# A change to a kernel

A Trainium2 kernel in raw Bass. Each change is traced through the code before it is run; then its result is given, and at the end why.

## The inputs

The reference program's inputs, by name, type and shape:

~~~text
L0_attn_x: float32 [1, 8192, 512]
L0_attn_wq: float32 [512, 512]
L0_attn_bq: float32 [512]
L0_attn_wk: float32 [512, 512]
L0_attn_bk: float32 [512]
L0_attn_wv: float32 [512, 512]
L0_attn_bv: float32 [512]
L0_attn_wbeta: float32 [512, 16]
L0_attn_bbeta: float32 [16]
L0_attn_wo: float32 [512, 512]
L0_attn_bo: float32 [512]
L0_attn_w1: float32 [512, 2048]
L0_attn_b1: float32 [2048]
L0_attn_w2: float32 [2048, 512]
L0_attn_b2: float32 [512]
L0_attn_ln1_scale: float32 [512]
L0_attn_ln2_scale: float32 [512]
L0_ffn_Win: float32 [512, 64]
L0_ffn_bin_: float32 [64]
L0_ffn_W1: float32 [64, 16]
L0_ffn_b1: float32 [64, 16]
L0_ffn_W2: float32 [64, 16]
L0_ffn_b2: float32 [64]
L0_ffn_Wout: float32 [64, 512]
L0_ffn_bout: float32 [512]
~~~

## The kernel

This version passes the check below. Parts that the changes do not touch are left out, as marked.

~~~python
import itertools
from contextlib import ExitStack
import concourse.bass as bass
import concourse.mybir as mybir
import numpy as np
F32 = mybir.dt.float32
F32R = mybir.dt.float32r
ALU = mybir.AluOpType
ACT = mybir.ActivationFunctionType
AX = mybir.AxisListType
P = 128
D = 512
NF = D // P
HEADS, HD = 16, 32
GROUPS = HEADS // 4
DFF = 2048
NM = DFF // P
TOK = 512
NB = TOK // P
SUP = 1024
CH = 32
NC = SUP // CH
NU = GROUPS * NC
TC = TOK // CH
TU = GROUPS * TC
P1, V1, K1, Q1, KT1 = range(5)
B2, P2, V2, K2, Q2 = range(5)
WIDE = 3 * CH
LN_EPS, RMS_EPS, NORM_EPS = 1e-5, 1e-6, 1e-6
SHORT = {"allow_slow_non_contiguous": True}
C_ID, C_GM, C_BD, C_EYE, C_POW, C_END = 0, 128, 192, 196, 228, 244
# ... lines 32 to 45 left out
    def __init__(self, sem):
        self.sem, self.count, self.work, self.waited = sem, 0, [], {}
    def do(self, issue, *waits):
        self.wait(*waits)
        self.count += 1
        self.work.append(("do", issue, None))
        return self.sem, self.count
    def wait(self, *waits):
        for w in waits:
            if w is None:
                continue
            if isinstance(w, list):
                self.wait(*w)
                continue
            sem, value = w
            if self.waited.get(id(sem), 0) < value:
                self.waited[id(sem)] = value
                self.work.append(("wait", sem, value))
    def dma(self, box, out, src, *waits, **kw):
        self.wait(*waits)
        box.count += 16
        self.work.append(("dma", (out, src, kw), box.sem))
        return box.sem, box.count
    def run(self, eng):
        for kind, what, arg in self.work:
            if kind == "wait":
                eng.wait_ge(what, arg)
            elif kind == "do":
                what(eng).then_inc(self.sem, 1)
            else:
                out, src, kw = what
                eng.dma_start(out, src, **kw).then_inc(arg, 16)
class Box:
    def __init__(self, sem):
        self.sem, self.count = sem, 0
def macaron(nc, a, consts, out, x1_d, z_d, heads_d, beta_d, lt_d):
    T = a["L0_attn_x"].shape[1]
    NT, NS = T // TOK, T // SUP
# ... lines 84 to 88 left out
    with top:
        def sem(name):
            return top.enter_context(nc.semaphore(name))
        def box(name):
            return Box(sem(name))
        pe, act, dve, pool, sp = (Lane(sem(f"s_{n}")) for n in ("pe", "act", "dve", "pool", "sp"))
        lanes = (pe, act, dve, pool, sp)
        def sbuf(stack, name, shape, dt=F32):
            return stack.enter_context(nc.sbuf_tensor(name, shape, dt))
        bank = [top.enter_context(nc.psum_tensor(f"bank{i}", [P, 512], F32)) for i in range(8)]
# ... lines 99 to 138 left out
            def ag(e):
                for b in range(NB):
                    r = e.bn_aggr(mv[:, b, :], stats[:, b, :])
                return r
# ... lines 143 to 148 left out
        def apply_norm(dst, src, rs, nm, got, freed):
            return [act.do(lambda e, b=b: e.activation(dst[:, b, :], src[:, b, :], ACT.Identity,
                                                       bias=nm[:, b:b + 1], scale=rs[:, b:b + 1]),
                           got, freed) for b in range(NB)]
        def apply_norm_block(dst, src, rs, nm, b, got, freed):
            return act.do(lambda e: e.activation(dst[:, b, :], src[:, b, :], ACT.Identity, bias=nm[:, b:b + 1],
                                                 scale=rs[:, b:b + 1]), got, freed)
        def turn(src, f, bk, got):
            def go(e):
                for b in range(NB):
                    r = e.transpose(bank[bk][:, b * P:(b + 1) * P], src[:, b, f * P:(f + 1) * P], ident)
                return r
            return pe.do(go, got, par, bank_read[bk])
        def hidden(xT, got, bk, relu, g, g_free, R, key, pace=2):
            def mm(e):
                for f in range(NF):
                    r = e.matmul(bank[bk][:, :], win[:, f, :], xT[:, f, :], start=f == 0, stop=f == NF - 1)
                return r
# ... lines 167 to 184 left out
        def ffn_out(g, got, buf, base, banks):
            done = []
            for b in range(NB):
                bk = banks[b % len(banks)]
                m = pe.do(lambda e, b=b, bk=bk: e.matmul(bank[bk][:, :], g[:, b * P:(b + 1) * P], wout[:, :],
                                                         start=True, stop=True), got, bank_read[bk])
                t = dve.do(lambda e, b=b, bk=bk: e.tensor_tensor(buf[:, b, :], bank[bk][:, :], buf[:, b, :],
                                                                 ALU.add), m, base)
                bank_read[bk] = t
                done.append(t)
            return done, m
        def add_row(buf, rowt, got):
            return [pool.do(lambda e, b=b: e.tensor_tensor(buf[:, b, :], buf[:, b, :], rowt[:, :], ALU.add),
                            got) for b in range(NB)]
        def load_split(pieces, stage, d_stage):
            ends = []
            free = [None] * len(stage)
            for i, (src, hi, lo) in enumerate(pieces):
                j = i % len(stage)
                s = stage[j]
                t = sp.dma(d_stage[j], s, src, free[j])
                th = act.do(lambda e, s=s, hi=hi: e.activation(hi, s, ACT.Copy), t)
                tl = dve.do(lambda e, s=s, hi=hi, lo=lo: e.tensor_tensor(lo, s, hi, ALU.subtract), th)
                free[j] = tl
                ends.append([th, tl])
            return ends
        def product(e, o, lhs, rhs, first, last):
            e.matmul(o, lhs[0], rhs[0], start=first, stop=False)
            e.matmul(o, lhs[0], rhs[1], start=False, stop=False)
            return e.matmul(o, lhs[1], rhs[0], start=False, stop=last)
        def flat(v):
            return v.rearrange("p u j -> p (u j)")
        def bd_build(lane, dst, src, n, *waits):
            return lane.do(lambda e: e.tensor_tensor(
                dst, src.unsqueeze(2).broadcast_to([P, n, 4, CH]),
                bdmask.unsqueeze(1).unsqueeze(3).broadcast_to([P, n, 4, CH]), ALU.mult), *waits)
        def bd_build_act(lane, dst, src, n, *waits):
            def go(e):
                for h in range(4):
                    r = e.activation(dst[:, :, h, :], src, ACT.Copy, scale=bdmask[:, h:h + 1])
                return r
            return lane.do(go, *waits)
        def barrier():
            now = [(ln.sem, ln.count) for ln in (pe, act, dve, pool) if ln.count]
            for ln in lanes:
                ln.wait(now)
        kinds = ("v", "q", "k")
        def projections():
            with ExitStack() as st:
# ... lines 234 to 276 left out
                X = [sbuf(st, f"X{i}", [P, NB, D]) for i in range(2)]
                Y = [sbuf(st, f"Y{i}", [P, NB, D]) for i in range(2)]
# ... lines 279 to 296 left out
                def front(t):
                    i = t % 2
                    got = sp.dma(d_x[i], X[i][:, :, :], x_v[t], x1_stored[i])
                    yield
                    tn = yield from layernorm(X[i], stats[0], mv[0], rs[0], nm[0], got, T1.get(("xn", t - 1)))
                    xn, xb = [], []
                    for b in range(NB):
                        xn += [apply_norm_block(Y[i], X[i], rs[0], nm[0], b, tn, T1.get(("hturn", t - 2)))]
                        xb += [dve.do(lambda e, b=b: e.tensor_tensor(X[i][:, b, :], X[i][:, b, :], boutb[:, :],
                                                                     ALU.add), xn[-1], half_b)]
                        T1["xn", t], T1["xb", t] = xn, xb
                        yield
                turn_banks = itertools.cycle((3, 4, 5))
                def turn_x(t, f):
                    i, bk = t % 2, next(turn_banks)
                    T1["xturn", t] = m = turn(Y[i], f, bk, T1["xn", t])
                    T1["xT", t] = bank_read[bk] = act.do(
                        lambda e: e.activation(xT[:, f, :], bank[bk][:, :], ACT.Copy), m, T1.get(("win", t - 1)))
                def s2(t):
                    return hidden(xT, T1["xT", t], next(turn_banks), relu, g[t % 2], T1.get(("wout", t - 2)), T1, t)
# ... lines 317 to 338 left out
                def turn_h(t, f):
                    hi, lo = hT
                    bk, free = next(turn_banks), T1.get(("proj", t - 1))
                    T1["hturn", t] = m = turn(Y[t % 2], f, bk, T1["h", t])
                    th = act.do(lambda e: e.activation(hi[:, f, :], bank[bk][:, :], ACT.Copy,
                                                       scale=ln1[:, f:f + 1]), m, free, tw)
                    T1["hT", t, f] = bank_read[bk] = dve.do(lambda e: e.scalar_tensor_tensor(
                        lo[:, f, :], bank[bk][:, :], ln1[:, f:f + 1], hi[:, f, :], ALU.mult, ALU.subtract),
                        m, th, free)
                def units(g4):
                    return slice(g4 * TC, (g4 + 1) * TC)
# ... lines 350 to 386 left out
                def store(t, kind, slot, g4, got):
                    u = units(g4)
                    stored[kind, g4] = sp.dma(d_hb[kind, g4], heads_d[t, :, slot, u, :], hb[:, slot, u, :], got)
                def prepare(t, g4):
                    u = units(g4)
                    K = hb[:, K1, u, :]
# ... lines 393 to 416 left out
                def spread(t, g4):
                    finish(prep[t, g4])
                    for u in range(g4 * TC, (g4 + 1) * TC, 4):
                        spread_four(t, u)
                def spread_four(t, u):
                    k = (u // 4) % 4
                    build, lane = (bd_build, pool) if k % 2 else (bd_build_act, act)
                    T1["bd", t, u // TC] = T1["bdk", k] = build(
                        lane, bdk[k][:, :, :, :], rawk[:, u:u + 4, :], 4, T1["kbT", t, u // TC],
                        T1.get(("bdu", k)))
                def gram(t, u):
                    k, g4 = (u // 4) % 4, u // TC
                    bk = 6 + k % 2
                    def mm(e):
                        for n in range(4):
                            r = e.matmul(bank[bk][:, n * WIDE:(n + 1) * WIDE].rearrange("p (s i) -> p s i", s=3),
                                         bdk[k][:, n, :, :].rearrange("p h j -> p (h j)"),
                                         hb[:, K1:KT1 + 1, u + n, :], start=True, stop=True)
                        return r
                    m = pe.do(mm, T1["bdk", k], T1["kT", t, g4], T1["q", t, g4], bank_read[bk])
                    T1["bdu", k] = m
                    gb = bank[bk][:, 0:4 * WIDE].rearrange("p (u s i) -> p u s i", s=3, i=CH)
                    t1 = dve.do(lambda e: e.tensor_tensor(
                        ltb[:, u:u + 4, :], gb[:, :, 2, :], gmask[:, 0:1, :].broadcast_to([P, 4, CH]), ALU.mult),
                        m, stored.get(("lt", g4)))
                    t2 = dve.do(lambda e: e.tensor_tensor(
                        hb[:, P1, u:u + 4, :], gb[:, :, 1, :], gmask[:, 1:2, :].broadcast_to([P, 4, CH]),
                        ALU.mult), m, stored.get(("p", g4)))
                    bank_read[bk] = [t1, t2]
                    T1["gram", t, g4] = m
# ... lines 447 to 450 left out
                def finish(*chains):
                    for c in chains:
                        for _ in c:
                            pass
# ... lines 455 to 464 left out
                def tick():
                    for c in list(chains):
                        if next(c, 0) == 0:
                            chains.remove(c)
                def project(t, kind, g4=0):
                    product_of(t, kind, g4)
                    if kind == "k":
                        prep[t, g4] = prepare(t, g4)
                        chains.append(prep[t, g4])
                    tick()
                def grams(t, u, n):
                    for m in range(n):
                        gram(t, u + 4 * m)
                for t in range(NT):
# ... lines 479 to 491 left out
                    for g4 in range(1, GROUPS):
                        if t:
                            grams(t - 1, g4 * TC, 2)
                        project(t, "v", g4)
                        if g4 == 1 and t + 1 < NT:
                            chains.append(x1_chain)
                        if t:
# ... lines 499 to 508 left out
                    for what, n in (("h", 0), ("h", 1), ("x", 0), ("g", 0), ("h", 2), ("g", 1), ("x", 1), ("h", 3),
                                    ("g", 2), ("x", 2), ("g", 3), ("x", 3)):
                        if what == "g":
                            gram(t, 4 * n)
                        elif what == "h" and t + 1 < NT:
                            turn_h(t + 1, n)
                        elif what == "x" and t + 2 < NT:
                            turn_x(t + 2, n)
                for g4 in range(1, GROUPS):
                    spread(NT - 1, g4)
                    grams(NT - 1, g4 * TC, 4)
                return [list(stored.values()), x1_stored]
        stored1 = projections()
        barrier()
        for ln in lanes:
            ln.wait(stored1)
        def delta():
            with ExitStack() as st:
                wo = sbuf(st, "wo_hi", [P, NF, D], F32R), sbuf(st, "wo_lo", [P, NF, D], F32R)
                bo = sbuf(st, "bo", [P, D])
                hd = [sbuf(st, f"hd{i}", [P, 5, TU, CH]) for i in range(2)]
                bg = [sbuf(st, f"bg2{i}", [P, TC, GROUPS]) for i in range(2)]
                lt = [sbuf(st, f"lt{i}", [P, NU, CH]) for i in range(2)]
                sysb = sbuf(st, "sysb", [P, CH, 4, CH])
                tmp = sbuf(st, "tmp", [P, 4 * 16 * 15])
                bdn = [sbuf(st, f"bdn{i}", [P, 4, 4, CH]) for i in range(2)]
                bdu = [sbuf(st, f"bdu{i}", [P, 4, 4, CH]) for i in range(2)]
                bdr = [sbuf(st, f"bdr{i}", [P, 4, 4, CH]) for i in range(2)]
                ur = [sbuf(st, f"ur{i}", [P, 4, 2, HD]) for i in range(2)]
                op = [sbuf(st, f"op{i}", [P, 4, 2, HD]) for i in range(3)]
                gt = [sbuf(st, f"gt{i}", [P, 4, CH]) for i in range(3)]
                psi = [sbuf(st, f"psi{i}", [P, 4, HD]) for i in range(3)]
                fi = [sbuf(st, f"fi{i}", [P, 4, HD]) for i in range(3)]
                sT = [sbuf(st, f"sT{i}", [P, 4, HD]) for i in range(2)]
                oT = [sbuf(st, f"oT{i}", [P, GROUPS, P]) for i in range(2)]
                oh = [(sbuf(st, f"oT_hi{i}", [P, GROUPS, P], F32R), sbuf(st, f"oT_lo{i}", [P, GROUPS, P], F32R))
                      for i in range(2)]
                x1b = [sbuf(st, f"x1b{i}", [P, D]) for i in range(2)]
                zb = [sbuf(st, f"zb{i}", [P, D]) for i in range(2)]
                stat2 = [sbuf(st, f"stat2{i}", [P, 6]) for i in range(2)]
                mv2 = [sbuf(st, f"mv2{i}", [P, 2]) for i in range(2)]
                rs2 = [sbuf(st, f"rs2{i}", [P, 1]) for i in range(2)]
                nm2 = [sbuf(st, f"nm2{i}", [P, 1]) for i in range(2)]
# ... lines 552 to 556 left out
                E = {}
                def load_tile(t):
                    i = t % 2
                    free = E.get(("tile", t - 2))
                    sp.dma(d_hd[i], hd[i][:, P2:Q2 + 1, :, :], heads_d[t], free)
                    got = sp.dma(d_hd[i], bg[i][:, :, :], beta_d[t], E.get(("hd", t - 2)))
                    E["hd", t] = [got]
                    yield
                    for g4 in range(GROUPS):
                        u = slice(g4 * TC, (g4 + 1) * TC)
                        E["hd", t] = [got, pool.do(lambda e, g4=g4, u=u: e.tensor_tensor(
                            hd[i][:, B2, u, :], hd[i][:, K2, u, :],
                            bg[i][:, :, g4:g4 + 1].broadcast_to([P, TC, HD]), ALU.mult), got, free)]
                        yield
                def solver(s):
                    L = lt[s % 2]
                    got = sp.dma(d_ltl[s % 2], L[:, :, :].rearrange("p (g c) i -> p g c i", g=GROUPS), lt_d[s],
                                 E.get(("lt", s - 2)))
                    yield DMA_WEIGHT
                    for i4 in range(0, CH, 4):
                        bk = 2 + (i4 // 4) % 2
                        def go(e, i4=i4, bk=bk):
                            for n in range(4):
                                r = e.transpose(bank[bk][:, n * P:(n + 1) * P], L[:, :, i4 + n], ident)
                            return r
                        m = pe.do(go, got, bank_read[bk])
                        ev = act.do(lambda e, i4=i4, bk=bk: e.activation(
                            sysb[:, i4:i4 + 4, :, :].rearrange("p i h j -> p (i h j)"), bank[bk][:, :], ACT.Copy),
                            m, E.get("back"))
                        bank_read[bk] = ev
                        yield TURN_WEIGHT
                    t = ev
                    N = sysb[:, :, :, :].rearrange("p i h j -> p h i j")
                    for j in range(1, CH - 1):
                        rows = CH - 1 - j
                        tt = tmp[:, 0:4 * rows * j].rearrange("p (h i k) -> p h i k", h=4, i=rows)
                        t = dve.do(lambda e, j=j, rows=rows, tt=tt: e.tensor_tensor(
                            tt, N[:, :, j + 1:CH, j:j + 1].broadcast_to([P, 4, rows, j]),
                            N[:, :, j:j + 1, 0:j].broadcast_to([P, 4, rows, j]), ALU.mult), t)
                        yield 4 * rows * j + 64
                        t = dve.do(lambda e, j=j, tt=tt: e.tensor_tensor(
                            N[:, :, j + 1:CH, 0:j], N[:, :, j + 1:CH, 0:j], tt, ALU.add), t)
                        yield 4 * rows * j + 64
                    for i4 in range(0, CH, 4):
                        bk = 2 + (i4 // 4) % 2
                        def back(e, i4=i4, bk=bk):
                            for n in range(4):
                                r = e.transpose(bank[bk][:, n * P:(n + 1) * P],
                                                sysb[:, i4 + n, :, :].rearrange("p h j -> p (h j)"), ident)
                            return r
                        m = pe.do(back, t, bank_read[bk])
                        ev = act.do(lambda e, i4=i4, bk=bk: e.activation(
                            L[:, :, i4:i4 + 4].rearrange("p u i -> p i u"),
                            bank[bk][:, :].rearrange("p (i u) -> p i u", i=4), ACT.Copy), m)
                        bank_read[bk] = ev
                        yield TURN_WEIGHT
                    E["back"] = m
                    E["nt", s] = ev
                DMA_WEIGHT, TURN_WEIGHT = 8192, 700
                total = DMA_WEIGHT + 2 * (CH // 4) * TURN_WEIGHT + 2 * sum(4 * (CH - 1 - j) * j + 64
                                                                           for j in range(1, CH - 1))
                share = total / (NC - 2)
                def advance(chain, weight):
                    while weight > 0:
                        weight -= next(chain, weight)
                    return weight
                def unit(b, c, n):
                    return b.rearrange("p (g c) j -> p g c j", g=GROUPS)[:, :, c % n, :]
                def lhs(b):
                    return b.rearrange("p h j -> p (h j)")
                UR, OUT_U, OUT_R = 4, 5, 1
                def wide(bk, n):
                    return bank[bk][:, n * WIDE:(n + 1) * WIDE].rearrange("p (s j) -> p s j", s=3)
                def narrow(bk):
                    return bank[bk][:, 0:4 * WIDE].rearrange("p (g s j) -> p g s j", g=4, s=3)
                def spread(c):
                    s, k = c // NC, c % 2
                    E["lt", s] = E["n", k] = bd_build_act(act, bdn[k][:, :, :, :], unit(lt[s % 2][:, :, :], c, NC),
                                                          4, E["nt", s], E.get(("bdn", k)))
                def products(c):
                    k, h = c % 2, hd[(c // TC) % 2]
                    def mm(e):
                        for n in range(4):
                            r = e.matmul(wide(UR, n), lhs(bdn[k][:, n, :, :]), h[:, V2:Q2 + 1, n * TC + c % TC, :],
                                         start=True, stop=True)
                        return r
                    m = pe.do(mm, E["n", k], bank_read[UR], E["hd", c // TC])
                    E["bdn", k] = m
                    t = dve.do(lambda e: e.tensor_tensor(
                        ur[k][:, :, :, :], narrow(UR)[:, :, 0:2, :],
                        h[:, V2:K2 + 1, :, :].rearrange("p s (g c) j -> p g s c j", g=GROUPS)[:, :, :, c % TC, :],
                        ALU.add), m, E.get(("bd", k)))
                    bank_read[UR] = t
                    r = bd_build(pool, bdr[k][:, :, :, :], ur[k][:, :, 1, :], 4, t, E.get(("out_r", k)))
                    u = bd_build(pool, bdu[k][:, :, :, :], ur[k][:, :, 0, :], 4, t, E.get(("out_u", k)))
                    E["bd", k] = [r, u]
                    E["bdr", k], E["bdu", k] = r, u
                def within_pe(c):
                    k, h = c % 2, hd[(c // TC) % 2]
                    def mm(bd, bk, made):
                        def go(e):
                            for n in range(4):
                                r = e.matmul(wide(bk, n), lhs(bd[k][:, n, :, :]), h[:, B2:V2 + 1, n * TC + c % TC, :],
                                             start=True, stop=True)
                            return r
                        return pe.do(go, made, E["hd", c // TC], bank_read[bk])
                    E["out_r", k] = mm(bdr, OUT_R, E["bdr", k])
                    E["out_u", k] = mm(bdu, OUT_U, E["bdu", k])
                def within_rest(c):
                    k, r, h = c % 2, c % 3, hd[(c // TC) % 2]
                    pu, pr = narrow(OUT_U), narrow(OUT_R)
                    tf = dve.do(lambda e: e.tensor_tensor(
                        fi[r][:, :, :], eye.unsqueeze(1).broadcast_to([P, 4, HD]), pr[:, :, B2, :],
                        ALU.subtract), E["out_r", k], E.get(("step", r)))
                    tg = dve.do(lambda e: e.tensor_tensor(gt[r][:, :, :], unit(h[:, Q2, :, :], c, TC),
                                                          pr[:, :, P2, :], ALU.subtract),
                                E["out_r", k], E.get(("sg", r)))
                    bank_read[OUT_R] = [tg, tf]
                    to = act.do(lambda e: e.activation(op[r][:, :, :, :], pu[:, :, B2:P2 + 1, :], ACT.Copy),
                                E["out_u", k], E.get(("o", r)), E.get(("psi", r)))
                    bank_read[OUT_U] = to
                    E["op", r], E["gt", r], E["fi", r] = to, tg, tf
                    E["tile", c // TC] = [E["out_u", k], tg]
                def turn_psi(c):
                    r = c % 3
                    E["psi", r] = dve.do(lambda e: e.transpose(psi[r][:, :, :], op[r][:, :, B2, :]), E["op", r],
                                         E.get(("st", r)))
                def tiles(e, bk, lhsT, rhs):
                    for n in range(4):
                        for h in range(4):
                            r = slice(32 * h, 32 * h + 32)
                            i = e.matmul(bank[bk][r, n * 32:(n + 1) * 32], lhsT[r, n, :], rhs[r, n, :],
                                         start=True, stop=True)
                    return i
                def step(c):
                    k, r = c % 2, c % 3
                    m = pe.do(lambda e: tiles(e, 6, fi[r], sT[k]), E["fi", r], E["state"], bank_read[6])
                    E["step", r] = m
                    E["state"] = E["st", r] = bank_read[6] = dve.do(lambda e: e.tensor_tensor(
                        sT[1 - k][:, :, :], bank[6][:, 0:P].rearrange("p (g d) -> p g d", g=4),
                        psi[r][:, :, :], ALU.add), m, E["psi", r], E.get(("sread", 1 - k)))
                def across_pe(c):
                    k, r = c % 2, c % 3
                    E["sg", r] = E["sread", k] = pe.do(lambda e: tiles(e, 7, sT[k], gt[r]), E["gt", r], bank_read[7])
                def across_rest(c):
                    r, o2 = c % 3, (c // 4) % 2
                    E["o", r] = E["oT", o2] = bank_read[7] = dve.do(lambda e: e.tensor_tensor(
                        oT[o2][:, :, (c % 4) * CH:(c % 4 + 1) * CH],
                        bank[7][:, 0:P].rearrange("p (g d) -> p g d", g=4),
                        op[r][:, :, P2, :], ALU.add), E["sg", r], E["op", r],
                        E.get(("oTr", o2)) if c % 4 == 0 else None)
                def residual(blk):
                    o2 = blk % 2
                    tx = sp.dma(d_x1b[o2], x1b[o2][:, :], x1_d[blk * P:(blk + 1) * P, :], E.get(("y", o2)))
                    yield
                    q = dve.do(lambda e: e.bn_stats(stat2[o2][:, :], x1b[o2][:, :]), tx)
                    q = dve.do(lambda e: e.bn_aggr(mv2[o2][:, :], stat2[o2][:, :]), q, E.get(("y", o2)))
                    q = pool.do(lambda e: e.tensor_scalar(rs2[o2][:, :], mv2[o2][:, 1:2], LN_EPS, None,
                                                          ALU.add), q, E.get(("y", o2)))
                    q = pool.do(lambda e: e.tensor_tensor(rs2[o2][:, :], rs2[o2][:, :], neg_half[:, 0:1],
                                                          ALU.pow), q)
                    yield
                    q = dve.do(lambda e: e.scalar_tensor_tensor(
                        nm2[o2][:, :], mv2[o2][:, 0:1], -1.0, rs2[o2][:, :], ALU.mult, ALU.mult), q)
                    y = act.do(lambda e: e.activation(zb[o2][:, :], x1b[o2][:, :], ACT.Identity,
                                                      bias=nm2[o2][:, 0:1], scale=rs2[o2][:, 0:1]),
                               q, E.get(("z", o2)))
                    E["y", o2] = y
                    yield
                    E["yb", o2] = pool.do(lambda e: e.tensor_tensor(zb[o2][:, :], zb[o2][:, :], bo[:, :],
                                                                    ALU.add), y, two)
                    yield
                def split_out(blk):
                    o2 = blk % 2
                    th = act.do(lambda e: e.activation(oh[o2][0][:, :, :], oT[o2][:, :, :], ACT.Copy),
                                E["oT", o2], E.get(("wo", o2)))
                    E["oh", o2] = E["oTr", o2] = pool.do(lambda e: e.tensor_tensor(
                        oh[o2][1][:, :, :], oT[o2][:, :, :], oh[o2][0][:, :, :], ALU.subtract), th,
                        E.get(("wo", o2)))
                def out_product(blk, f):
                    o2 = blk % 2
                    m = pe.do(lambda e: product(e, bank[0][:, :], (oh[o2][0][:, f, :], oh[o2][1][:, f, :]),
                                                (wo[0][:, f, :], wo[1][:, f, :]), f == 0, f == NF - 1),
                              E["oh", o2], wo_ready, bank_read[0] if f == 0 else None)
                    if f == NF - 1:
                        E["wo", o2] = m
                        t = dve.do(lambda e: e.tensor_tensor(zb[o2][:, :], bank[0][:, :], zb[o2][:, :], ALU.add),
                                   m, E["yb", o2])
                        bank_read[0] = t
                        E["z", o2] = sp.dma(d_z[o2], z_d[blk * P:(blk + 1) * P, :], zb[o2][:, :], t)
                first = solver(0)
                next(first)
                for _ in load_tile(0):
                    pass
                d_st2 = [box(f"d_st2{i}") for i in range(4)]
                wo_ready = load_split([(a["L0_attn_wo"][k * P:(k + 1) * P, :], wo[0][:, k, :], wo[1][:, k, :])
                                       for k in range(NF)], [b[:, :] for b in x1b + zb], d_st2)
                E["y", 0] = E["y", 1] = E["z", 0] = E["z", 1] = wo_ready
                two = sp.dma(d_wo, bo[:, :], row(a["L0_attn_bo"], D))
                E["state"] = dve.do(lambda e: e.memset(sT[0][:, :, :], 0.0))
                for _ in first:
                    pass
                steps, credit = iter(()), 0
                ahead = load_tile(1)
                chunks = NS * NC
                spread(0)
                for c in range(chunks + 8):
                    if c % NC == 0 and c // NC + 1 < NS:
                        steps, credit = solver(c // NC + 1), 0
                    if c % NC == NC - 1:
                        for _ in steps:
                            pass
                    if c % 4 == 2 and (c - 6) // 4 >= 0 and (c - 6) // 4 < chunks // 4:
                        res = residual((c - 6) // 4)
                    if 3 <= c < chunks + 3:
                        step(c - 3)
                    if c < chunks:
                        products(c)
                    if 3 <= c < chunks + 3:
                        across_pe(c - 3)
                    if 1 <= c <= chunks:
                        within_pe(c - 1)
                    if c + 1 < chunks:
                        spread(c + 1)
                    if c >= 8:
                        out_product((c - 8) // 4, (c - 8) % 4)
                    credit = advance(steps, credit + share / 2)
                    if 1 <= c <= chunks:
                        within_rest(c - 1)
                    if 3 <= c < chunks + 3:
                        across_rest(c - 3)
                        if c % 4 == 2:
                            split_out((c - 6) // 4)
                    credit = advance(steps, credit + share / 2)
                    if 1 <= c <= chunks:
                        turn_psi(c - 1)
                    if c % TC == 2 and c // TC >= 1 and c // TC + 1 < NT:
                        ahead = load_tile(c // TC + 1)
                    if c % TC in (2, 8, 9, 10, 11, 12):
                        next(ahead, 0)
                    if c >= 6:
                        next(res, 0)
                return [E["z", 0], E["z", 1]]
        stored2 = delta()
        barrier()
        for ln in lanes:
            ln.wait(stored2)
        def dense():
            with ExitStack() as st:
                w1 = sbuf(st, "w1_hi", [P, NF, DFF], F32R), sbuf(st, "w1_lo", [P, NF, DFF], F32R)
                w2 = sbuf(st, "w2_hi", [P, NM, D], F32R), sbuf(st, "w2_lo", [P, NM, D], F32R)
                b1m = sbuf(st, "b1m", [P, NM])
                ln2 = sbuf(st, "ln2", [P, NF])
                b2b = sbuf(st, "b2b", [P, D])
                hT = sbuf(st, "h2_hi", [P, NF, TOK], F32R), sbuf(st, "h2_lo", [P, NF, TOK], F32R)
                xT = sbuf(st, "x2T", [P, NF, TOK])
                Z = [sbuf(st, f"Z{i}", [P, NB, D]) for i in range(2)]
                H = sbuf(st, "H", [P, NB, D])
# ... lines 815 to 821 left out
                ss = sbuf(st, "ss3", [P, NB])
                relu = [dict(t=sbuf(st, f"relu3{i}", [P, TOK]), read=None) for i in range(2)]
                d_w = box("d_w3")
                d_Z = [box(f"d_Z{i}") for i in range(2)]
                d_out = [box(f"d_out{i}") for i in range(2)]
                d_H = box("d_H")
                R = {}
                def load_z(t):
                    return sp.dma(d_Z[t % 2], Z[t % 2][:, :, :], z_v[t], R.get(("out", t - 2)))
# ... lines 831 to 834 left out
                def rms(t):
                    z, got = Z[t % 2], R["z", t]
                    for b in range(NB):
                        q = act.do(lambda e, b=b: e.activation(H[:, b, :], z[:, b, :], ACT.Square,
                                                               accum_out=ss[:, b:b + 1]), got, R.get("xturn"),
                                   R.get("x1z"), R.get("hs"))
                        if b == 1:
                            yield
                    q = dve.do(lambda e: e.tensor_scalar(ss[:, :], ss[:, :], 1.0 / D, RMS_EPS, ALU.mult, ALU.add), q)
                    q = pool.do(lambda e: e.tensor_tensor(ss[:, :], ss[:, :], neg_half, ALU.pow), q)
                    yield
                    R["hs"] = [dve.do(lambda e, b=b: e.tensor_scalar(H[:, b, :], z[:, b, :], ss[:, b:b + 1], None,
                                                                     ALU.mult), q) for b in range(NB)]
                    yield
                def turn_h(f):
                    bk = 6 + f % 2
                    R["hturn"] = m = turn(H, f, bk, R["hs"])
                    th = act.do(lambda e: e.activation(hT[0][:, f, :], bank[bk][:, :], ACT.Copy,
                                                       scale=ln2[:, f:f + 1]), m, R.get("up_pe"), tw)
                    R["hT", f] = bank_read[bk] = dve.do(lambda e: e.scalar_tensor_tensor(
                        hT[1][:, f, :], bank[bk][:, :], ln2[:, f:f + 1], hT[0][:, f, :], ALU.mult, ALU.subtract),
                        th, R.get("up_pe"))
                def residual(t):
                    z = Z[t % 2]
                    got = sp.dma(d_H, H[:, :, :], x1_v[t], R.get("xturn"), R["hturn"])
                    yield
                    yield
                    ends, sums = [], []
                    for b in range(NB):
                        q = pool.do(lambda e, b=b: e.tensor_tensor(z[:, b, :], z[:, b, :], H[:, b, :], ALU.add),
                                    got, R["hs"])
                        sums.append(q)
                        ends.append(pool.do(lambda e, b=b: e.tensor_tensor(z[:, b, :], z[:, b, :], b2b[:, :],
                                                                           ALU.add), q, tw))
                        R["x1z"], R["sb", t] = sums, ends
                        if b == 1:
                            yield
                def mlp_up(m):
                    bk, k = m % 2, m % 2
                    c = slice(m * P, (m + 1) * P)
                    for f in range(NF):
                        t = pe.do(lambda e, f=f: product(e, bank[bk][:, :], (w1[0][:, f, c], w1[1][:, f, c]),
                                                         (hT[0][:, f, :], hT[1][:, f, :]), f == 0, f == NF - 1),
                                  R["hT", f], w1_ready[m // 4], bank_read[bk] if f == 0 else None)
                    R["up_pe"] = t
                    t = act.do(lambda e: e.activation(gl[k][:, :], bank[bk][:, :], ACT.Gelu_apprx_tanh,
                                                      bias=b1m[:, m:m + 1]), t, R.get(("gl", k)))
                    bank_read[bk] = t
                    th = act.do(lambda e: e.activation(gh[k][0][:, :], gl[k][:, :], ACT.Copy), t, R.get(("gh", k)))
                    tl = dve.do(lambda e: e.tensor_tensor(gh[k][1][:, :], gl[k][:, :], gh[k][0][:, :], ALU.subtract),
                                th, R.get(("gh", k)))
                    R["gl", k], R["up", m] = tl, tl
                def mlp_down(m):
                    k = m % 2
                    def mm(e):
                        for b in range(NB):
                            r = product(e, bank[2 + b][:, :], [x[:, b * P:(b + 1) * P] for x in gh[k]],
                                        (w2[0][:, m, :], w2[1][:, m, :]), m == 0, m == NM - 1)
                        return r
                    t = pe.do(mm, R["up", m], w2_ready[m], bank_read[2:6] if m == 0 else None)
                    R["gh", k], R["down"] = t, t
                def x2(t):
                    z, ends = Z[t % 2], []
                    for b in range(NB):
                        q = dve.do(lambda e, b=b: e.tensor_tensor(z[:, b, :], bank[2 + b][:, :], z[:, b, :], ALU.add),
                                   R["down"], R["sb", t])
                        bank_read[2 + b] = q
                        ends.append(q)
                    R["x2", t] = ends
                def ffn(t):
                    z = Z[t % 2]
                    tn = yield from layernorm(z, stats, mv, rs, nm, R["x2", t], R.get("xn"))
                    R["xn"] = xn = []
                    xb = []
                    for b in range(NB):
                        xn.append(apply_norm_block(H, z, rs, nm, b, tn, [R["hturn"], R.get("xturn"), R.get("x1z")]))
                        xb.append(pool.do(lambda e, b=b: e.tensor_tensor(z[:, b, :], z[:, b, :], boutb[:, :],
                                                                         ALU.add), xn[-1]))
                        if b == 1:
                            yield
                    yield
                    for f in range(NF):
                        bk = 6 + f % 2
                        R["xturn"] = m = turn(H, f, bk, xn)
                        R["xT"] = bank_read[bk] = act.do(lambda e, f=f, bk=bk: e.activation(
                            xT[:, f, :], bank[bk][:, :], ACT.Copy), m, R.get(("win", 0)))
                        if f % 2:
                            yield
                    yield from hidden(xT, R["xT"], 6, relu, g, R.get("wout"), R, 0, pace=4)
                    ends = []
                    for b in range(NB):
                        bk = 6 + b % 2
                        R["wout"] = m = pe.do(lambda e, b=b, bk=bk: e.matmul(
                            bank[bk][:, :], g[:, b * P:(b + 1) * P], wout[:, :], start=True, stop=True),
                            R["g", 0], bank_read[bk])
                        q = dve.do(lambda e, b=b, bk=bk: e.tensor_tensor(z[:, b, :], bank[bk][:, :], z[:, b, :],
                                                                         ALU.add), m, xb)
                        bank_read[bk] = q
                        ends.append(q)
                        if b % 2:
                            yield
                    R["out", t] = sp.dma(d_out[t % 2], out_v[t], z[:, :, :], ends)
                def finish(*chains):
                    for c in chains:
                        for _ in c:
                            pass
                finish(rms(0))
                for f in range(NF):
                    turn_h(f)
                stage = [xT[:, f, :] for f in range(NF)] + [Z[1][:, b, :] for b in range(NB)]
                d_st3 = [box(f"d_st3{i}") for i in range(len(stage))]
                pieces = []
                for n in range(4):
                    c = slice(n * D, (n + 1) * D)
                    pieces += [(a["L0_attn_w1"][k * P:(k + 1) * P, c], w1[0][:, k, c], w1[1][:, k, c])
                               for k in range(NF)]
                pieces += [(a["L0_attn_w2"][m * P:(m + 1) * P, :], w2[0][:, m, :], w2[1][:, m, :])
                           for m in range(NM)]
                split = load_split(pieces, stage, d_st3)
                w1_ready, w2_ready = [split[4 * n:4 * n + 4] for n in range(4)], split[16:]
                R["out", -1] = R["win", 0] = split[-8:]
                for t in range(NT):
                    after = ffn(t - 1) if t else iter(())
                    left = [after]
                    for m in range(NM):
                        mlp_up(m)
                        if m == NM - 1 and t + 1 < NT:
                            finish(*left, ahead)
                            turn_h(0)
                            turn_h(1)
                        if m:
                            mlp_down(m - 1)
                        if m == 6:
                            left.append(residual(t))
                        for chain in left:
                            next(chain, 0)
                        if m == 10 and t + 1 < NT:
                            finish(*left)
                            R["z", t + 1] = load_z(t + 1)
                            ahead = rms(t + 1)
                        if m >= 13 and t + 1 < NT:
                            next(ahead, 0)
                    if t + 1 < NT:
                        turn_h(2)
                        turn_h(3)
                    else:
                        finish(*left)
                    mlp_down(NM - 1)
                    x2(t)
                finish(ffn(NT - 1))
# ... lines 985 to 989 left out
        def _(eng):
            sp.run(eng)
        @block.scalar
        def _(eng):
            act.run(eng)
        @block.vector
        def _(eng):
            dve.run(eng)
        @block.gpsimd
        def _(eng):
            pool.run(eng)
        @block.tensor
        def _(eng):
            pe.run(eng)
_INS = ['L0_attn_x', 'L0_attn_wq', 'L0_attn_bq', 'L0_attn_wk', 'L0_attn_bk', 'L0_attn_wv', 'L0_attn_bv',
        'L0_attn_wbeta', 'L0_attn_bbeta', 'L0_attn_wo', 'L0_attn_bo', 'L0_attn_w1', 'L0_attn_b1', 'L0_attn_w2',
        'L0_attn_b2', 'L0_attn_ln1_scale', 'L0_attn_ln2_scale', 'L0_ffn_Win', 'L0_ffn_bin_', 'L0_ffn_W1',
        'L0_ffn_b1', 'L0_ffn_W2', 'L0_ffn_b2', 'L0_ffn_Wout', 'L0_ffn_bout']
def kernel(**inputs):
# ... lines 1009 to 1015 left out
    for name in _INS:
        v = _np.ascontiguousarray(inputs[name])
        arrays[f"in_{name}"] = v
        args[name] = nc.dram_tensor(f"in_{name}", v.shape, _mybir.dt.from_np(v.dtype), kind="ExternalInput").ap()
    arrays["consts"] = shape_constants()
    consts = nc.dram_tensor("consts", arrays["consts"].shape, f32, kind="ExternalInput").ap()
    shape = inputs['L0_attn_x'].shape
    T = shape[1]
    out = nc.dram_tensor("out", shape, f32, kind="ExternalOutput").ap()
    x1_d = nc.dram_tensor("x1_scratch", (T, D), f32).ap()
    z_d = nc.dram_tensor("z_scratch", (T, D), f32).ap()
    heads_d = nc.dram_tensor("heads_scratch", (T // TOK, P, 4, TU, CH), f32).ap()
    beta_d = nc.dram_tensor("beta_scratch", (T // TOK, P, TC, GROUPS), f32).ap()
    lt_d = nc.dram_tensor("lt_scratch", (T // SUP, P, GROUPS, NC, CH), f32).ap()
# ... lines 1030 to 1033 left out
~~~

## The check

Each version is built for the chip and then run in the instruction-level simulator with its race detector on. The run must end, and the outputs must be finite and agree with the reference within bounds. A version can fail by a data race, a semaphore race, a deadlock, NaN or inf, wrong values, a read of memory that it has not written, or a refusal by the build. The simulator fills memory that was never written with NaN and refuses most reads of bytes that still belong to an earlier tile. The race detector takes semaphore waits and drains, with what follows from them, as order. Queue order serves between TensorE's matmuls and transposes, except in the row-tile case below; on another engine it does not order a compute instruction's write after an earlier compute instruction's read, whatever the distance. It also counts as data races, when nothing orders them, two engines on one PSUM bank and 32-partition quadrant, reads included; two matmuls from different row tiles of one tiling mode into one bank and quadrant; and two Pool instructions in which different Q7 cores both read or both write the same 16 partitions, the cores being counted from each operand's start partition. A wait on an engine's compute instruction covers its earlier compute instructions. Most reads of SBUF or PSUM bytes last written under another tensor's name are refused, padding included.

## Change 1, to the kernel above

~~~diff
--- before.py
+++ after.py
@@ -532,8 +532,8 @@
                 sysb = sbuf(st, "sysb", [P, CH, 4, CH])
                 tmp = sbuf(st, "tmp", [P, 4 * 16 * 15])
                 bdn = [sbuf(st, f"bdn{i}", [P, 4, 4, CH]) for i in range(2)]
-                bdu = [sbuf(st, f"bdu{i}", [P, 4, 4, CH]) for i in range(2)]
-                bdr = [sbuf(st, f"bdr{i}", [P, 4, 4, CH]) for i in range(2)]
+                bdu = [sbuf(st, f"bdu{i}", [P, 4, 4, CH]) for i in range(3)]
+                bdr = [sbuf(st, f"bdr{i}", [P, 4, 4, CH]) for i in range(3)]
                 ur = [sbuf(st, f"ur{i}", [P, 4, 2, HD]) for i in range(2)]
                 op = [sbuf(st, f"op{i}", [P, 4, 2, HD]) for i in range(3)]
                 gt = [sbuf(st, f"gt{i}", [P, 4, CH]) for i in range(3)]
@@ -585,17 +585,21 @@
                             m, E.get("back"))
                         bank_read[bk] = ev
                         yield TURN_WEIGHT
-                    t = ev
+                    parts = [(dve, slice(0, 4))] if s else [(dve, slice(0, 3)), (pool, slice(3, 4))]
+                    t = [ev] * len(parts)
                     N = sysb[:, :, :, :].rearrange("p i h j -> p h i j")
                     for j in range(1, CH - 1):
                         rows = CH - 1 - j
                         tt = tmp[:, 0:4 * rows * j].rearrange("p (h i k) -> p h i k", h=4, i=rows)
-                        t = dve.do(lambda e, j=j, rows=rows, tt=tt: e.tensor_tensor(
-                            tt, N[:, :, j + 1:CH, j:j + 1].broadcast_to([P, 4, rows, j]),
-                            N[:, :, j:j + 1, 0:j].broadcast_to([P, 4, rows, j]), ALU.mult), t)
+                        for n, (lane, hs) in enumerate(parts):
+                            nh = hs.stop - hs.start
+                            t[n] = lane.do(lambda e, j=j, rows=rows, tt=tt, hs=hs, nh=nh: e.tensor_tensor(
+                                tt[:, hs], N[:, hs, j + 1:CH, j:j + 1].broadcast_to([P, nh, rows, j]),
+                                N[:, hs, j:j + 1, 0:j].broadcast_to([P, nh, rows, j]), ALU.mult), t[n])
                         yield 4 * rows * j + 64
-                        t = dve.do(lambda e, j=j, tt=tt: e.tensor_tensor(
-                            N[:, :, j + 1:CH, 0:j], N[:, :, j + 1:CH, 0:j], tt, ALU.add), t)
+                        for n, (lane, hs) in enumerate(parts):
+                            t[n] = lane.do(lambda e, j=j, tt=tt, hs=hs: e.tensor_tensor(
+                                N[:, hs, j + 1:CH, 0:j], N[:, hs, j + 1:CH, 0:j], tt[:, hs], ALU.add), t[n])
                         yield 4 * rows * j + 64
                     for i4 in range(0, CH, 4):
                         bk = 2 + (i4 // 4) % 2
@@ -634,7 +638,7 @@
                     E["lt", s] = E["n", k] = bd_build_act(act, bdn[k][:, :, :, :], unit(lt[s % 2][:, :, :], c, NC),
                                                           4, E["nt", s], E.get(("bdn", k)))
                 def products(c):
-                    k, h = c % 2, hd[(c // TC) % 2]
+                    k, r3, h = c % 2, c % 3, hd[(c // TC) % 2]
                     def mm(e):
                         for n in range(4):
                             r = e.matmul(wide(UR, n), lhs(bdn[k][:, n, :, :]), h[:, V2:Q2 + 1, n * TC + c % TC, :],
@@ -647,12 +651,12 @@
                         h[:, V2:K2 + 1, :, :].rearrange("p s (g c) j -> p g s c j", g=GROUPS)[:, :, :, c % TC, :],
                         ALU.add), m, E.get(("bd", k)))
                     bank_read[UR] = t
-                    r = bd_build(pool, bdr[k][:, :, :, :], ur[k][:, :, 1, :], 4, t, E.get(("out_r", k)))
-                    u = bd_build(pool, bdu[k][:, :, :, :], ur[k][:, :, 0, :], 4, t, E.get(("out_u", k)))
+                    r = bd_build(pool, bdr[r3][:, :, :, :], ur[k][:, :, 1, :], 4, t, E.get(("out_r", r3)))
+                    u = bd_build(pool, bdu[r3][:, :, :, :], ur[k][:, :, 0, :], 4, t, E.get(("out_u", r3)))
                     E["bd", k] = [r, u]
-                    E["bdr", k], E["bdu", k] = r, u
+                    E["bdr", r3], E["bdu", r3] = r, u
                 def within_pe(c):
-                    k, h = c % 2, hd[(c // TC) % 2]
+                    k, h = c % 3, hd[(c // TC) % 2]
                     def mm(bd, bk, made):
                         def go(e):
                             for n in range(4):
@@ -663,20 +667,20 @@
                     E["out_r", k] = mm(bdr, OUT_R, E["bdr", k])
                     E["out_u", k] = mm(bdu, OUT_U, E["bdu", k])
                 def within_rest(c):
-                    k, r, h = c % 2, c % 3, hd[(c // TC) % 2]
+                    r, h = c % 3, hd[(c // TC) % 2]
                     pu, pr = narrow(OUT_U), narrow(OUT_R)
                     tf = dve.do(lambda e: e.tensor_tensor(
                         fi[r][:, :, :], eye.unsqueeze(1).broadcast_to([P, 4, HD]), pr[:, :, B2, :],
-                        ALU.subtract), E["out_r", k], E.get(("step", r)))
+                        ALU.subtract), E["out_r", r], E.get(("step", r)))
                     tg = dve.do(lambda e: e.tensor_tensor(gt[r][:, :, :], unit(h[:, Q2, :, :], c, TC),
                                                           pr[:, :, P2, :], ALU.subtract),
-                                E["out_r", k], E.get(("sg", r)))
+                                E["out_r", r], E.get(("sg", r)))
                     bank_read[OUT_R] = [tg, tf]
                     to = act.do(lambda e: e.activation(op[r][:, :, :, :], pu[:, :, B2:P2 + 1, :], ACT.Copy),
-                                E["out_u", k], E.get(("o", r)), E.get(("psi", r)))
+                                E["out_u", r], E.get(("o", r)), E.get(("psi", r)))
                     bank_read[OUT_U] = to
                     E["op", r], E["gt", r], E["fi", r] = to, tg, tf
-                    E["tile", c // TC] = [E["out_u", k], tg]
+                    E["tile", c // TC] = [E["out_u", r], tg]
                 def turn_psi(c):
                     r = c % 3
                     E["psi", r] = dve.do(lambda e: e.transpose(psi[r][:, :, :], op[r][:, :, B2, :]), E["op", r],
@@ -760,42 +764,50 @@
                 ahead = load_tile(1)
                 chunks = NS * NC
                 spread(0)
-                for c in range(chunks + 8):
+                OWN, STEP = 2, 4
+                DONE = 3 + STEP
+                def ready_block(c, lag):
+                    blk, at = divmod(c - DONE - lag, 4)
+                    return (blk, at) if 0 <= blk < chunks // 4 else (None, at)
+                res = iter(())
+                for c in range(chunks + DONE - 3 + 5):
                     if c % NC == 0 and c // NC + 1 < NS:
                         steps, credit = solver(c // NC + 1), 0
                     if c % NC == NC - 1:
                         for _ in steps:
                             pass
-                    if c % 4 == 2 and (c - 6) // 4 >= 0 and (c - 6) // 4 < chunks // 4:
-                        res = residual((c - 6) // 4)
-                    if 3 <= c < chunks + 3:
-                        step(c - 3)
+                    own, across = 0 <= c - OWN < chunks, 0 <= c - STEP < chunks
+                    blk, at = ready_block(c, 0)
+                    if at == 0 and blk is not None:
+                        res = residual(blk)
+                    if across:
+                        step(c - STEP)
                     if c < chunks:
                         products(c)
-                    if 3 <= c < chunks + 3:
-                        across_pe(c - 3)
-                    if 1 <= c <= chunks:
-                        within_pe(c - 1)
+                    if across:
+                        across_pe(c - STEP)
+                    if own:
+                        within_pe(c - OWN)
                     if c + 1 < chunks:
                         spread(c + 1)
-                    if c >= 8:
-                        out_product((c - 8) // 4, (c - 8) % 4)
+                    out_blk, f = ready_block(c, 2)
+                    if out_blk is not None:
+                        out_product(out_blk, f)
                     credit = advance(steps, credit + share / 2)
-                    if 1 <= c <= chunks:
-                        within_rest(c - 1)
-                    if 3 <= c < chunks + 3:
-                        across_rest(c - 3)
-                        if c % 4 == 2:
-                            split_out((c - 6) // 4)
+                    if own:
+                        within_rest(c - OWN)
+                    if across:
+                        across_rest(c - STEP)
+                    if at == 0 and blk is not None:
+                        split_out(blk)
                     credit = advance(steps, credit + share / 2)
-                    if 1 <= c <= chunks:
-                        turn_psi(c - 1)
+                    if own:
+                        turn_psi(c - OWN)
                     if c % TC == 2 and c // TC >= 1 and c // TC + 1 < NT:
                         ahead = load_tile(c // TC + 1)
                     if c % TC in (2, 8, 9, 10, 11, 12):
                         next(ahead, 0)
-                    if c >= 6:
-                        next(res, 0)
+                    next(res, 0)
                 return [E["z", 0], E["z", 1]]
         stored2 = delta()
         barrier()
@@ -948,10 +960,11 @@
                     c = slice(n * D, (n + 1) * D)
                     pieces += [(a["L0_attn_w1"][k * P:(k + 1) * P, c], w1[0][:, k, c], w1[1][:, k, c])
                                for k in range(NF)]
-                pieces += [(a["L0_attn_w2"][m * P:(m + 1) * P, :], w2[0][:, m, :], w2[1][:, m, :])
-                           for m in range(NM)]
+                    pieces += [(a["L0_attn_w2"][m * P:(m + 1) * P, :], w2[0][:, m, :], w2[1][:, m, :])
+                               for m in range(4 * n, 4 * n + 4)]
                 split = load_split(pieces, stage, d_st3)
-                w1_ready, w2_ready = [split[4 * n:4 * n + 4] for n in range(4)], split[16:]
+                w1_ready = [split[8 * n:8 * n + 4] for n in range(4)]
+                w2_ready = [split[8 * (m // 4) + 4 + m % 4] for m in range(NM)]
                 R["out", -1] = R["win", 0] = split[-8:]
                 for t in range(NT):
                     after = ffn(t - 1) if t else iter(())
~~~

### Trace

1. The diff, hunk by hunk.
 - `bdu` and `bdr` go from 2 to 3 buffers each.
 - `solver`: for `s == 0` the elimination splits into heads 0-2 on `dve` and head 3 on `pool`. `t` becomes a list with one entry per lane. `tmp` and `sysb` are touched.
 - `products`, `within_pe` and `within_rest`: keys `out_r`, `out_u`, `bdr` and `bdu` go modulo 3, while `ur` and `bdn` stay modulo 2.
 - Main loop: lags become `OWN, STEP = 2, 4`. Block work moves through `ready_block`, and the trip count becomes `chunks + 9`.
 - `dense`: the weight pieces interleave w1 and w2, and the ready lists are re-indexed.

2. Space. One `[P, 4, 4, CH]` buffer is 512 fp32, or 2 KiB per partition, so the growth is 4 KiB. The printed `delta` buffers come to about 196.75 KiB: `hd` 80, `lt` 32, `sysb` 16, the `wo` pair 16, `bdn`/`bdu`/`bdr` 16, `oh` 8, and so on. The Trainium skill's SBUF page gives about 208 KiB usable per partition. The outer buffers (`win`, `wout`, constants) are in left-out lines, so the total cannot be formed, and a refusal is not shown.

3. Solver operands and waits. `t = [ev] * len(parts)` gives two entries. Each lane's multiply waits `t[n]`, its add waits the multiply, and its next multiply waits the add. `pe.do(back, t, ...)` gets a list, which `wait` opens with `isinstance(w, list)`, so the transposes wait on both lanes. The pool operands are SBUF fp32, `[P, 1, rows, j]`, elementwise, which Pool may run. `lane` is used at call time, and `hs` and `nh` are bound as defaults. No stale capture.

4. Does the split of `sysb` keep the lanes apart? `N` is `p h i j`. DVE reads and writes `N[:, 0:3]` and Pool `N[:, 3:4]`. Head h always sits at the same 32 columns of each row i, whatever j is. The sets are disjoint through all j, and `back` waits for both.

5. Does the split of `tmp` keep them apart? `tt = tmp[:, 0:4 * rows * j].rearrange("p (h i k) -> p h i k", h=4, i=rows)` is rebuilt for each j, so head h starts at element `h * rows * j`, which moves with j.
 - j=1, rows=30: the stride is 30. DVE has [0, 90), Pool [90, 120).
 - j=2, rows=29: the stride is 58. DVE has [0, 174), Pool [174, 232).
 - j=15, rows=16: the stride is 240. DVE has [0, 720), Pool [720, 960), which ends exactly at the size of `tmp`.
 - j=30, rows=1: the stride is 30 again. DVE has [0, 90), Pool [90, 120).
 So DVE's multiply at j=2 writes [90, 120), the elements that Pool writes and reads as `tt[:, hs]` at j=1.

6. Does anything order these? DVE's j=2 multiply waits `t[0]`, DVE's own j=1 add, and that waits DVE's own j=1 multiply. No DVE wait names the pool semaphore inside the loop. Pool's j=1 instructions wait `ev` and then only `pool.sem`. The first place where the lanes meet is `back`, after j=30. The solver is drained by `for _ in first: pass`, so no other instruction stands between. The Trainium skill's overview says that engines run in parallel and meet only through semaphores. Pool's add at j=1 reading [90, 120) and DVE's multiply at j=2 writing them are thus unordered on every schedule.

7. The shrinking half as well: from j=16 the stride falls (j=16: 240; j=17, rows=14: 238). Pool's j=17 multiply writes [714, 952), while DVE's j=16 add reads [0, 720). The overlap [714, 720) is unordered too. The race therefore runs both ways.

8. Could it show as wrong values first? If DVE at j=2 overtook Pool's j=1 add, head 3 would add a wrong product. That depends on timing, while the missing order does not, so the detector has grounds regardless.

9. Solver for s >= 1: `parts` is DVE alone with all four heads, a single chain. Its first `sysb` write waits `E["back"]`, and `back` of s=0 waited for both lanes. DVE's `tmp` writes follow that copy, so Pool's old reads are covered.

10. Three-deep `bdr`/`bdu`. `products(c)` writes slot c%3 waiting `E["out_r", r3]`, set by `within_pe(c-3)` in trip c-1. `within_pe(c-2)` in trip c reads slot (c-2)%3, filled in trip c-2. For c=5: it writes slot 2 after chunk 2's matmul (trip 4), and chunk 3 is read from slot 0. `ur[k]` waits `E["bd", k]` from c-2, so it too is covered.

11. Three-deep `fi`, `gt`, `op`, `psi`. In trip c `step(c-4)` uses slot (c-4)%3, and `within_rest(c-2)` writes another slot. Its old user is chunk c-5, stepped in trip c-1, so `E["step", r]`, `E["sg", r]` and `E["o", r]` name the right reader. `turn_psi` waits `E["st", r]`, chunk c-5's.

12. Tiles. `load_tile(t)` starts at c = 16(t-1)+2, after `within_rest` of chunk 16(t-1) in the same trip, so `E["tile", t-2]` is already final. Closed.

13. Blocks. DONE is 7: block 0 is split in trip 7, after `across_rest(3)`. `residual(0)` advances in trips 7 to 10, which sets `E["yb", 0]` before `out_product(0, 3)` in trip 12. The last block's f=3 falls in trip chunks+8, the last of `range(chunks + 9)`. Negative trips give `None`. Closed.

14. Dense pieces. Each n gives four w1 and then four w2 pieces. `split[8 * n:8 * n + 4]` is w1 and `8 * (m // 4) + 4 + m % 4` is w2; m=15 gives 31, the last of 32. `split[-8:]` still covers the last use of all eight stages.

15. Weighing. The pipeline and weight reordering hold. The split solver places each head in `tmp` at an offset that changes with j, and its two lanes share no wait in the loop. That is certain on every schedule and comes before the main chunk loop. The space total, partly unseen, is the only other doubt. The forecast is a data race on `tmp` between VectorE and Pool in `solver(0)`.

Verdict before the run: it fails with a data race (chance of passing: 4 in 100).

### Result

The version failed with a data race.

~~~text
RaceCondition: Single-core race (core 0)
WRITE(tmp) without proper synchronization with prior op READ(tmp) which is Pool instruction #366, but this WRITE is only synchronized with Pool instructions through #360.
Prior Instruction I-18342 :  PL TensorTensor wait:S[s_pool]>=360 out=[dt.float32@sysb_set+352:[[4096, 128], [128, 30]]] in=[dt.float32@sysb_set+352:[[4096, 128], [128, 30]], dt.float32@tmp_set+90:[[960, 128], [1, 30]]] op=AluOpType.add  update:S[s_pool]++1
Current Instruction I-11117 : DVE TensorTensor wait:S[s_dve]>=1689 out=[dt.float32@tmp_set:[[960, 128], [1, 174]]] in=[dt.float32@sysb_set+386:[[4096, 128], [32, 3], [128, 29], [0, 2]], dt.float32@sysb_set+256:[[4096, 128], [32, 3], [0, 29], [1, 2]]] op=AluOpType.mult  update:S[s_dve]++1
~~~

## Trying a fix

Steps 5 and 6 found this. Pool #366 is the j=1 add reading `tmp_set+90`, 30 elements; the DVE write of 174 elements is the j=2 multiply, waiting only `s_dve` 1689. Each head needs a `tmp` range that does not move with j.

~~~diff
--- before.py
+++ after.py
@@ -591,5 +591,6 @@
                     for j in range(1, CH - 1):
                         rows = CH - 1 - j
-                        tt = tmp[:, 0:4 * rows * j].rearrange("p (h i k) -> p h i k", h=4, i=rows)
+                        tt = tmp[:, :].rearrange("p (h x) -> p h x", h=4)[:, :, 0:rows * j].rearrange(
+                            "p h (i k) -> p h i k", i=rows)
                         for n, (lane, hs) in enumerate(parts):
                             nh = hs.stop - hs.start
~~~

The product `rows * j` peaks at 240, for j=15 and j=16, so four fixed ranges of 240 fill the 960 elements exactly. DVE keeps [0, 720) and Pool [720, 960) for every j, and no space is added. The head stride costs one more access dimension, within the four that the `sysb` operands already use. What remains is a fault that this race hid in the deeper pipeline or the unseen space total; the recounted waits hold. Chance of passing: 91 in 100.

The patched version passed the check.

The run confirms that fixed head ranges remove the unordered pair; the patched version was not run on a chip. The patch cures the fault and adds no wait. "DVE keeps [0, 720) and Pool [720, 960) for every j" holds in `solver(0)`; for s >= 1 DVE takes all 960 elements, ordered after Pool through `E["back"]`. No run tested the pipeline or dense hunks alone.

## Why change 1 failed

The deciding rule is in the Trainium skill's overview: engines run in parallel and are ordered only through semaphores. In the first kernel the packed view of `tmp` was safe because one `dve` chain through `t` did all four heads, so each multiply waited for the add that had read the previous product.

A chip would be exposed too: if DVE overwrote the product before Pool's add read it, head 3 would add a wrong one. That outcome was not run.

The trace in hindsight. Steps 5 and 6 decided it, the first with the overlapping ranges and the second with the missing wait; the message names this pair. Step 7's second overlap, [714, 720) between Pool at j=17 and DVE at j=16, recounts correctly and is also absent from the patched version. Step 2 left the space total open because of left-out lines; the simulator run shows that the build accepted the failing version. The patched version keeps the lags, the three-deep buffers and the dense reordering, and its pass agrees with steps 9 to 14.

To carry over. When a loop over one scratch buffer is split between engines, compute each lane's element range in every trip: a packed view whose stride depends on the loop index moves the border, so ranges disjoint within one trip can overlap across trips. Where they overlap and one side writes, a wait must order the two accesses, or each lane needs a range that does not move.
